# A change to a kernel

A Trainium2 kernel in raw Bass. Each change is traced through the code before it is run; then its result is given, and at the end why.

## The inputs

The reference program's inputs, by name, type and shape:

~~~text
x: float32 [4, 1024, 256]
ctx_1024: float32 [4, 77, 256]
mask_BxSxS2_bk1: bool [4, 1024, 77]
L0_attn_Wq: float32 [256, 256]
L0_attn_bq: float32 [256]
L0_attn_Wk: float32 [256, 256]
L0_attn_bk: float32 [256]
L0_attn_Wv: float32 [256, 256]
L0_attn_bv: float32 [256]
L0_attn_Wo: float32 [256, 256]
L0_attn_bo: float32 [256]
L0_attn_W_cross: float32 [16, 16, 16]
L0_attn_shift_weights: float32 [16, 8]
L0_attn_gate: float32 [16]
L0_xattn_Wq: float32 [256, 256]
L0_xattn_Wk: float32 [256, 256]
L0_xattn_Wv: float32 [256, 256]
L0_xattn_Wo: float32 [256, 256]
L0_ffn_w_gate: int32 [768, 256]
L0_ffn_w_up: int32 [768, 256]
L0_ffn_w_down: int32 [256, 768]
~~~

## The kernel

This version passes the check below. Parts that the changes do not touch are left out, as marked.

~~~python
from contextlib import ExitStack
import concourse.bass as bass
from concourse import mybir
F32 = mybir.dt.float32
F32R = mybir.dt.float32r
BF16 = mybir.dt.bfloat16
I32 = mybir.dt.int32
U8 = mybir.dt.uint8
ALU = mybir.AluOpType
ACT = mybir.ActivationFunctionType
AX = mybir.AxisListType.X
P = 128
NEG = -1.0e30
EPS = 1e-5
HG = 4
SLOTS = 6
Q_RUNS = ((0, 0, 3), (3, 0, 2), (5, 0, 1))
K_RUNS = ((0, 0, 3), (3, 1, 2), (5, 2, 1))
def need(eng, semaphore, count):
    if count > 0:
        eng.wait_ge(semaphore, count)
def program(nc, x, ctx_t, mask_t, Wq, bq, Wk_t, bk, Wv_t, bv, Wo_t, bo, W_cross, shift_w, gate,
            xWq, xWk, xWv, xWo, gate_t, up_t, down_t, out):
    B, S, D = x.shape
    S2 = ctx_t.shape[2]
    H, HD = W_cross.shape[0], W_cross.shape[1]
    MS = shift_w.shape[1]
    HID = gate_t.shape[1]
    KT = D // P
    HT = HID // P
    CH = 512
    J = CH // P
    G = B * H // HG
    GB = H // HG
    HP = P // HD
    SK = 80
    R = SLOTS * HD
    RM = R + 2
    MR = 96
    VW = 2 * HD
    VC = HD + 1
    NKT = S // P
    NB = 3
    SCALE = float(HD) ** -0.5
    WSCALE = 1.0 / 127.0
    NCH = B * S // CH
    DT = S * H // P
    assert (D, HD, S, S2 <= SK, HG * VW, NCH) == (256, 16, 1024, True, P, 2 * B)
    def dram(name, shape, dt):
        return nc.dram_tensor(name, shape, dt, kind="Internal").ap()
# ... lines 51 to 59 left out
    with root:
        side = ["left"]
        def sb(scope, name, shape, dt=F32):
            return scope.enter_context(nc.sbuf_tensor(name, shape, dt, side=side[0]))
        def sem(name):
            return root.enter_context(nc.semaphore(name))
        def sems(name, n):
            return [sem(f"{name}{i}") for i in range(n)]
        bank = [root.enter_context(nc.psum_tensor(f"bank{i}", [P, 512], F32)) for i in range(8)]
        s_phase = sem("s_phase")
        def arrive(eng):
            eng.drain().then_inc(s_phase, 1)
        def barrier(eng, n):
            arrive(eng)
            eng.wait_ge(s_phase, 5 * n)
# ... lines 75 to 88 left out
        vx = sb(root, "vx", [SK, B, H, VC])
        NSUM = J + 7
        def moments(v, s_sum, c, src, stat, mom, ve, sign=1.0):
            for j in range(J):
                nc.vector.bn_stats(stat[:, j], src[:, j]).then_inc(s_sum, 1)
            v.wait_ge(s_sum, NSUM * c + J)
            even, odd = stat[:, :, 1], stat[:, :, 4]
# ... lines 96 to 103 left out
            nc.vector.tensor_tensor(ve, mom[:, 4], mom[:, 5], ALU.add).then_inc(s_sum, 1)
        def cut_products(dst, terms):
            n = 0
            for a, b in terms:
                for i, j in ((0, 0), (0, 1), (1, 0)):
                    mm = nc.tensor.matmul(dst, a[:, i], b[:, j], start=(n == 0), stop=(n == 3 * len(terms) - 1))
                    n += 1
            return mm
# ... lines 112 to 187 left out
        TB, QKB, VB = (0, 1), (2, 3, 4, 5), (6, 7)
        FOLD, CTXK, CTXV = (4, 5), (6, 7), (2, 3)
        FOLDB = bank[FOLD[1]][:, D:D + KT]
        N_SMALL = 2 + KT
        def part_at(n, part):
            return 2 - part if n < KT else part
        def qkv_sync(sp):
# ... lines 195 to 214 left out
            for dst, src in ((wo, Wo_t), (xwq, xWq), (xwo, xWo)):
                sp.dma_start(dst[:], src.rearrange("(t p) n -> p t n", p=P)).then_inc(s_later, 16)
            sp.dma_start(bo_b[:], bo.rearrange("(a n) -> a n", a=1).to_broadcast([P, D])).then_inc(s_later, 16)
            def chunk(c):
# ... lines 219 to 244 left out
        def qkv_gpsimd(g):
# ... lines 246 to 262 left out
            def weight_low(raw, w, which):
                g.wait_ge(s_wh, which + 1)
                nc.gpsimd.tensor_tensor(w[:, 1], raw[:], w[:, 0].bitcast(F32), ALU.subtract).then_inc(s_kl, 1)
            nc.gpsimd.memset(kp[:], 0.0).then_inc(s_con, 1)
            power1(g, 0)
            nc.gpsimd.memset(vx[:], 0.0).then_inc(s_con, 1)
            g.wait_ge(s_con, 2)
            nc.gpsimd.memset(vx[0:S2, :, :, HD:VC], 1.0).then_inc(s_con, 1)
            weight_low(n_k, wk, 0)
            weight_low(n_v, wv, 1)
# ... lines 273 to 293 left out
            def low(c, n):
                g.wait_ge(s_m, 4 * c + n + 1)
                nc.gpsimd.tensor_tensor(parts[:, c % 2, n, part_at(n, 2)], rest[:, n], parts[:, c % 2, n, part_at(n, 1)],
                                        ALU.subtract).then_inc(s_lo, 1)
# ... lines 298 to 305 left out
        def power1(g, c):
            g.wait_ge(s_sum, NSUM * (c + 1))
            need(g, s_xn, J * (c - 1))
            nc.gpsimd.tensor_tensor(rstd[:, c % 2], ve[:, c % 2], mhalf[:], ALU.pow).then_inc(s_pow, 1)
            g.wait_ge(s_pow, c + 1)
            nc.gpsimd.tensor_tensor(negm[:, c % 2], mom[:, c % 2, 0], rstd[:, c % 2], ALU.mult).then_inc(s_nm, 1)
        def qkv_vector(v):
            def stats1(c):
                v.wait_ge(ldx[c], 16)
                need(v, s_nm, c - 1)
                moments(v, s_sum, c, xres[:, c], stat[:, c % 2], mom[:, c % 2], ve[:, c % 2], -1.0)
            def turned_low(c):
                for k in range(KT):
                    v.wait_ge(s_xh, KT * c + k + 1)
                    nc.vector.tensor_tensor(xnt[:, c % 2, 1, k], bank[TB[k]][:], xnt[:, c % 2, 0, k].bitcast(F32),
                                            ALU.subtract).then_inc(s_xt, 1)
            def split(c, n):
                u = c % 2
                v.wait_ge(s_hi, 4 * c + n + 1)
                need(v, s_lo, 4 * (c - 1) + n + 1)
                nc.vector.scalar_tensor_tensor(rest[:, n], bank[QKB[n]][:], qkb[:, n // KT, n % KT:n % KT + 1],
                                               parts[:, u, n, part_at(n, 0)], ALU.add, ALU.subtract).then_inc(s_r, 1)
# ... lines 328 to 397 left out
            def view(w):
                return w.rearrange("(t p) n -> p t n", p=P)
# ... lines 400 to 405 left out
            def normalise1(c):
                u = c % 2
                a.wait_ge(s_nm, c + 1)
                need(a, s_tr, KT * (c - 1))
                for j in range(J):
                    nc.scalar.activation(xn[:, u, j], xres[:, c, j], ACT.Identity, scale=rstd[:, u, j:j + 1],
                                         bias=negm[:, u, j:j + 1]).then_inc(s_xn, 1)
# ... lines 413 to 417 left out
            def turned(c):
                need(a, s_vm, 2 * (c - 1))
                for k in range(KT):
                    a.wait_ge(s_tr, KT * c + k + 1)
                    nc.scalar.activation(xnt[:, c % 2, 0, k], bank[TB[k]][:], ACT.Identity).then_inc(s_xh, 1)
# ... lines 423 to 439 left out
            def high(c, n):
                a.wait_ge(s_qk, 4 * c + n + 1)
                nc.scalar.activation(parts[:, c % 2, n, part_at(n, 0)], bank[QKB[n]][:], ACT.Identity,
                                     bias=qkb[:, n // KT, n % KT:n % KT + 1]).then_inc(s_hi, 1)
            def middle(c, n):
                a.wait_ge(s_r, 4 * c + n + 1)
                nc.scalar.activation(parts[:, c % 2, n, part_at(n, 1)], rest[:, n], ACT.Identity).then_inc(s_m, 1)
# ... lines 447 to 461 left out
        def qkv_tensor(t):
            def turn(c):
                t.wait_ge(s_xn, J * (c + 1))
                for k in range(KT):
                    need(t, s_xt, KT * (c - 1) + k + 1)
                    for j in range(J):
                        m = nc.tensor.transpose(bank[TB[k]][:, j * P:(j + 1) * P],
                                                xn[:, c % 2, j, k * P:(k + 1) * P], ident[:])
                    m.then_inc(s_tr, 1)
            def values(c, w):
                need(t, s_ve, 2 * (c - 1) + w + 1)
                if c == 0:
                    t.wait_ge(s_kp, 3 * KT)
                for i in range(2):
                    tok = slice((2 * w + i) * P, (2 * w + i + 1) * P)
                    m = cut_products(bank[VB[w]][:, i * D:(i + 1) * D],
                                     [(xnt[:, c % 2, :, k, tok], wv[:, :, k]) for k in range(KT)])
                m.then_inc(s_vm, 1)
# ... lines 480 to 545 left out
        NST = len(st_units)
# ... lines 547 to 552 left out
        NMX = len(ring)
        NPS, LAG, LATE = 16, 3, 3
        MXB, STB, PVB = (0, 1, 2), (3, 4, 5), (6, 7)
        NMB, NSB = len(MXB), len(STB)
        plan, at = [], 0
# ... lines 558 to 568 left out
        def place_self(scope, n):
            for i in range(len(stq), len(stq) + n):
                stq.append(sb(scope, f"stq{i}", [P, 2, HG, 512], BF16))
                stk.append(sb(scope, f"stk{i}", [P, HG, S], BF16))
                va.append(sb(scope, f"va{i}", [P, NKT, VC, HG]))
# ... lines 574 to 581 left out
        NLD = 2 * len(Q_RUNS) + len(K_RUNS) + 1
# ... lines 583 to 594 left out
        NOUT = 16 * (HG + 1)
# ... lines 596 to 612 left out
        def self_sync(sp):
            def maxima(g, c):
                sp.wait_ge(s_mxe, g * NMX + ring.index(("t", c)) + 1)
                sp.dma_start(stq[g % NB][R:RM, c].rearrange("a h q -> a (h q)"),
                             mrow[:, g % 2, c]).then_inc(md[g % 2][c], 16)
            def store(g):
                b, i = g // GB, g % GB
                sp.wait_ge(s_u, 2 * g + 2)
                for h in range(HG):
                    row = HD * (HG * (i % 2) + h)
                    sp.dma_start(oall[row:row + HD, b, i // 2],
                                 u_out[h * VW:h * VW + HD, g % 2]).then_inc(us[g % 2], 16)
                rows = S // DT * HG
                sp.dma_start(den[rows * i:rows * (i + 1), b],
                             u_out[HD:P:VW, g % 2].rearrange("a (c t) -> a c t", t=DT)).then_inc(us[g % 2], 16)
            maxima(0, 0)
            for g in range(G):
# ... lines 630 to 643 left out
        def self_gpsimd(g):
            g.wait_ge(s_later, 16 * 4)
            for c in range(NCH):
                for j in range(J):
                    nc.gpsimd.tensor_tensor(xres[:, c, j], xres[:, c, j], bo_b[:], ALU.add).then_inc(s_xb, 1)
            power2(g, 0)
            power2(g, 1)
        def self_vector(v, first):
            def item(g, n):
                kind, m = ring[n]
                N = g * NMX + n
                src = bank[MXB[N % NMB]]
                v.wait_ge(s_mxf, N + 1)
                if kind == "t":
                    nc.vector.tensor_copy(mrow[:, g % 2, m], src[0:32, 0:P // 2].bitcast(BF16)).then_inc(s_mxe, 1)
                    return
                half, k, r, h0, hb, _, w, _ = mx_units[m]
                nc.vector.tensor_reduce(pm[:, k, h0:h0 + hb, r],
                                        src[:, 0:hb * w].rearrange("p (h w) -> p h w", h=hb),
                                        AX, ALU.max).then_inc(s_mxe, 1)
                if m == n_half - 1 or m == len(mx_units) - 1:
                    parts_of_max(g, half, N)
            def parts_of_max(g, c, N):
                v.wait_ge(s_mxe, N + 1)
                m = pm[:, c].rearrange("p h r -> p (h r)")
                if c:
                    nc.vector.tensor_tensor(mxv[:], m, pm[:, 2].rearrange("p h r -> p (h r)"), ALU.max).then_inc(s_cmb, 1)
                    v.wait_ge(s_cmb, 3 * g + 2)
                    m = mxv[:]
                nc.vector.tensor_copy(mt[:, c, 0], m).then_inc(s_cmb, 1)
                v.wait_ge(s_cmb, 3 * g + (3 if c else 1))
                nc.vector.tensor_tensor(mt[:, c, 1], m, mt[:, c, 0], ALU.subtract).then_inc(s_mt, 1)
# ... lines 676 to 688 left out
        def self_scalar(a):
            def outputs(g, c):
                if c == 0:
                    need(a, us[g % 2], NOUT * (g // 2))
                a.wait_ge(s_pv, g * NST + half_end[c])
                nc.scalar.activation(u_out[:, g % 2, c * 512:(c + 1) * 512], bank[PVB[c]][:],
                                     ACT.Identity).then_inc(s_u, 1)
            for i in range(2, NB):
                load_self(a, i)
            for g in range(G):
                for u, (half, kt, h0, hb, q0, n, diag) in enumerate(st_units):
                    U = g * NST + u
# ... lines 701 to 708 left out
            outputs(G - 1, 1)
        def self_tensor(t, first):
            def maxima(g, n):
                i, N = g % NB, g * NMX + n
                kind, m = ring[n]
                dst = bank[MXB[N % NMB]]
                if n == 0:
                    t.wait_ge(ld[i], 16 * NLD * (g // NB + 1))
                need(t, s_mxe, N + 1 - NMB)
                if kind == "t":
                    t.wait_ge(s_mt, 2 * g + m + 1)
                    nc.tensor.transpose(dst[0:32, 0:P // 2].bitcast(BF16),
                                        mt[:, m].rearrange("p t m -> p (t m)"), identb[:]).then_inc(s_mxf, 1)
                    return
                half, k, r, h0, hb, k0, w, diag = mx_units[m]
                for h in range(hb):
                    mm = nc.tensor.matmul(dst[:, h * w:(h + 1) * w],
                                          stq[i][0:R, half, h0 + h, r * P:(r + 1) * P],
                                          stk[i][0:R, h0 + h, k0:k0 + w],
                                          start=(h == 0), stop=not diag, skip_group_check=True)
                if diag:
                    mm = nc.tensor.matmul(dst[:, 0:hb * w].rearrange("p (h w) -> p h w", h=hb)[:, :, w - P:w],
                                          identb[:], tri_q[:, 0:hb], start=False, stop=True, skip_group_check=True)
                mm.then_inc(s_mxf, 1)
            def scores(g, u):
                i, U = g % NB, g * NST + u
# ... lines 735 to 745 left out
                if diag:
                    mm = nc.tensor.matmul(dst[:, 0:hb * n].rearrange("p (h n) -> p h n", h=hb)[:, :, 0:P],
                                          identb[:], tri_k[:, 0:hb], start=False, stop=True, skip_group_check=True)
                mm.then_inc(s_st, 1)
            def products(g, s):
                half, kt, first, end, fresh, last, q0, n, hb = sets[s]
                if fresh:
                    need(t, s_u, 2 * g + half - 1)
                t.wait_ge(s_ex, g * NST + end)
                for h in range(HG):
                    mm = nc.tensor.matmul(bank[PVB[half]][h * VW:h * VW + VC, q0:512], va[g % NB][:, kt, :, h],
                                          prob[:, (g * NST + first + h // hb) % NPS, (h % hb) * n:(h % hb + 1) * n],
                                          start=fresh, stop=last)
                mm.then_inc(s_pv, end - first)
            if first:
                for n in range(NMX - 1):
# ... lines 762 to 765 left out
            for g in range(G):
                for what, which, ahead in plan:
# ... lines 768 to 773 left out
                    elif what == "p" and g + ahead >= 0:
                        products(g + ahead, which)
                    elif what == "r" and g + ahead < G:
                        maxima(g + ahead, which)
            for s in range(len(sets)):
                if joint_end[s] - 1 > NST - 1 - LAG:
# ... lines 780 to 794 left out
        cs_hi = sem("c_hi")
        cs_r = sem("c_r")
        cs_m = sem("c_m")
        cs_lo = sem("c_lo")
        cso = sems("c_so", 2)
        OB, QB, BB, EB = (0, 1), (4, 5), (6, 7), 2
        TB2 = (2, 3)
        N_EARLY = 3
        def store_shares(sp, b):
            sp.wait_ge(s_rd, 5 * (b + 1))
            sp.dma_start(rd3[b].rearrange("c h (k t) -> (h k) c t", t=DT), r3[:, b % 2]).then_inc(s_rs, 16)
        def load_shares(sp, b):
            sp.wait_ge(s_rs, 16 * (b + 1))
            sp.dma_start(rd[:, b], rd3[b].rearrange("c h s -> (c h) s")).then_inc(s_rl, 16)
# ... lines 809 to 822 left out
        def spread(t, c, k):
            b, u = c // 2, c % 2
            t.wait_ge(s_rl, 16 * (b + 1))
            n = KT * c + k
            need(t, s_on, n if c < N_EARLY else n - 1)
            nc.tensor.matmul(bank[EB if c < N_EARLY else BB[k]][:], sel[:, k], rd[:, b, u * CH:(u + 1) * CH],
                             start=True, stop=True).then_inc(s_bc, 1)
        def quotients(v, c, k):
            b, u = c // 2, c % 2
            v.wait_ge(s_bc, KT * c + k + 1)
            o = oall[:, b, k, u * CH:(u + 1) * CH]
            nc.vector.tensor_tensor(o, bank[EB if c < N_EARLY else BB[k]][:], o, ALU.mult).then_inc(s_on, 1)
        def project2(t, c):
            t.wait_ge(s_on, KT * (c + 1))
            for w in range(2):
                need(t, s_x1, 2 * (c - 1) + w + 1)
                for i in range(2):
                    for k in range(KT):
                        mm = nc.tensor.matmul(bank[OB[w]][:, i * D:(i + 1) * D],
                                              oall[:, c // 2, k, (c % 2) * CH + (2 * w + i) * P:(c % 2) * CH + (2 * w + i + 1) * P], wo[:, k],
                                              start=(k == 0), stop=(k == KT - 1))
                mm.then_inc(s_pj, 1)
        def sums2(v, c):
            u = c % 3
            v.wait_ge(s_xb, J * (c + 1))
            for w in range(2):
                v.wait_ge(s_pj, 2 * c + w + 1)
                x_ = xres[:, c, 2 * w:2 * w + 2].rearrange("p j d -> p (j d)")
                nc.vector.tensor_tensor(x_, bank[OB[w]][:], x_, ALU.add).then_inc(s_x1, 1)
            v.wait_ge(s_x1, 2 * c + 2)
            need(v, cs_nm, c - 2)
            moments(v, cs_sum, c, xres[:, c], cstat[:, u], cmom[:, u], cve[:, u], -1.0)
        def power2(g, c):
            u = c % 3
            g.wait_ge(cs_sum, NSUM * (c + 1))
            need(g, cs_xn, J * (c - 2))
            nc.gpsimd.tensor_tensor(crstd[:, u], cve[:, u], mhalf[:], ALU.pow).then_inc(cs_pow, 1)
            g.wait_ge(cs_pow, c + 1)
            nc.gpsimd.tensor_tensor(cneg[:, u], cmom[:, u, 0], crstd[:, u], ALU.mult).then_inc(cs_nm, 1)
        self_early = {}
        def early(at, fn):
            self_early[at] = fn
        early(8, lambda t: spread(t, 0, 0))
        early(10, lambda t: spread(t, 0, 1))
# ... lines 867 to 872 left out
        EARLY = self_early
        def mid_early_vector(v):
            for c in range(2):
                for k in range(KT):
                    quotients(v, c, k)
                sums2(v, c)
            for k in range(KT):
                quotients(v, 2, k)
        def mid_sync(sp):
            def store_queries(c, n):
                b, u = c // 2, c % 2
                sp.wait_ge(cs_lo, KT * c + n + 1)
                sp.dma_start(xq3[b, n, :, :, u * CH:(u + 1) * CH].rearrange("c p s -> p c s"),
                             cparts[:, u, n]).then_inc(cso[u], 16)
            load_keys(sp)
            for c in range(NCH):
                for n in range(KT):
                    store_queries(c, n)
                if c == 0:
                    store_shares(sp, B - 1)
                    load_shares(sp, B - 1)
                    load_later(sp)
                if c in (3, 4, 5):
                    for w in range(2):
                        sp.wait_ge(cso[w], 16 * KT)
                    load_cross(sp, c - 3)
            for w in range(2):
                sp.wait_ge(cso[w], 16 * KT * B)
        def mid_gpsimd(g):
            def low(c, n):
                g.wait_ge(cs_m, KT * c + n + 1)
                nc.gpsimd.tensor_tensor(cparts[:, c % 2, n, 2], crest[:, n], cparts[:, c % 2, n, 1],
                                        ALU.subtract).then_inc(cs_lo, 1)
            power2(g, 2)
            for c in range(NCH):
                for n in range(KT):
                    low(c, n)
                if c + 3 < NCH:
                    power2(g, c + 3)
            g.wait_ge(cs_lo, KT * NCH)
        def mid_vector(v):
            def split(c, n):
                v.wait_ge(cs_hi, KT * c + n + 1)
                need(v, cs_lo, KT * (c - 1) + n + 1)
                nc.vector.scalar_tensor_tensor(crest[:, n], bank[QB[n]][:], SCALE, cparts[:, c % 2, n, 0],
                                               ALU.mult, ALU.subtract).then_inc(cs_r, 1)
            for k in range(KT):
                quotients(v, 3, k)
            sums2(v, 2)
            for c in range(NCH):
                for n in range(KT):
                    split(c, n)
                if c + 4 < NCH:
                    for k in range(KT):
                        quotients(v, c + 4, k)
                if c + 3 < NCH:
                    sums2(v, c + 3)
                if c == 0:
                    shares(v, B - 1)
        def mid_scalar(a):
            def normalise(c):
                a.wait_ge(cs_nm, c + 1)
                need(a, cs_tr, KT * (c - 1))
                for j in range(J):
                    nc.scalar.activation(cxn[:, c % 2, j], xres[:, c, j], ACT.Identity,
                                         scale=crstd[:, c % 3, j:j + 1],
                                         bias=cneg[:, c % 3, j:j + 1]).then_inc(cs_xn, 1)
            def turned(c):
                need(a, cs_q, KT * (c - 1))
                for k in range(KT):
                    a.wait_ge(cs_tr, KT * c + k + 1)
                    nc.scalar.activation(cxnt[:, c % 2, k], bank[TB2[k]][:], ACT.Identity).then_inc(cs_xt, 1)
            def middle(c, n):
                a.wait_ge(cs_r, KT * c + n + 1)
                nc.scalar.activation(cparts[:, c % 2, n, 1], crest[:, n], ACT.Identity).then_inc(cs_m, 1)
            normalise(0)
# ... lines 949 to 963 left out
        def mid_tensor(t):
            def turn(c):
                t.wait_ge(cs_xn, J * (c + 1))
                for k in range(KT):
                    need(t, cs_xt, KT * (c - 1) + k + 1)
                    for j in range(J):
                        mm = nc.tensor.transpose(bank[TB2[k]][:, j * P:(j + 1) * P],
                                                 cxn[:, c % 2, j, k * P:(k + 1) * P], ident[:])
                    mm.then_inc(cs_tr, 1)
            project2(t, 2)
            turn(0)
            t.wait_ge(s_u, 2 * G)
            for k in range(KT):
                spread(t, 3, k)
            for c in range(NCH):
                t.wait_ge(cs_xt, KT * (c + 1))
                for n in range(KT):
                    need(t, cs_r, KT * (c - 1) + n + 1)
                    for k in range(KT):
                        mm = nc.tensor.matmul(bank[QB[n]][:], xwq[:, k, n * P:(n + 1) * P], cxnt[:, c % 2, k],
                                              start=(k == 0), stop=(k == KT - 1))
                    mm.then_inc(cs_q, 1)
                if c + 4 < NCH:
                    for k in range(KT):
                        spread(t, c + 4, k)
                if c + 1 < NCH:
                    turn(c + 1)
                if c + 3 < NCH:
                    project2(t, c + 3)
            t.wait_ge(cs_xt, KT * NCH)
            t.wait_ge(cs_r, KT * NCH)
        NST2, NPS2, LAG2, AHEAD, LATE2 = 2 * HG, 8, 3, 2, 2
        def cross_items(g):
            todo = [[] for u in range(NST2)]
            b, i = g // GB - 1, g % GB
            if b >= 0 and i == 2:
                todo[5].append(("s", 2 * b, 0))
                todo[6].append(("s", 2 * b, 1))
                todo[7].append(("o", 2 * b, 0))
            if b >= 0 and i == 3:
                todo[0].append(("o", 2 * b, 1))
                todo[1].append(("s", 2 * b + 1, 0))
                todo[2].append(("s", 2 * b + 1, 1))
                todo[4].append(("o", 2 * b + 1, 0))
                todo[6].append(("o", 2 * b + 1, 1))
            if g + AHEAD - 1 < G:
                todo[LATE2].append(("t", g + AHEAD - 1, 1))
            if g + AHEAD < G:
                ring = maxima_of(g + AHEAD)
                for n, item in enumerate(ring):
                    todo[LATE2 + n * (NST2 - LATE2) // len(ring)].append(item)
            return todo
        def maxima_of(g):
            return [("m", g, m) for m in range(6)] + [("t", g, 0)] + [("m", g, m) for m in range(6, 8)]
        lead2 = []
        for g in range(AHEAD):
            lead2 += maxima_of(g)
            if g + 1 < AHEAD:
                lead2.append(("t", g, 1))
        steps2 = [cross_items(g) for g in range(G)]
        order2 = lead2 + [item for step in steps2 for due in step for item in due]
        place2 = {item: n for n, item in enumerate(order2)}
        NMX2 = len(order2)
        N_LATE = NCH - 2
        plan2 = []
        for u in range(NST2):
            plan2.append(("s", u, 0))
            plan2 += [("p", half, -1) for half in range(2) if HG * (half + 1) - 1 == NST2 + u - LAG2]
            plan2 += [("p", half, 0) for half in range(2) if HG * (half + 1) - 1 == u - LAG2]
            plan2.append(("r", u, 0))
        xld = sems("d_ld", GB)
        s_kx = sem("d_kx")
        s_mu = sem("d_mu")
        s_mk = sem("d_mk")
        xs_set = sem("d_set")
        xs_mxf = sem("d_mxf")
        xs_mxe = sem("d_mxe")
        xs_cmb = sem("d_cmb")
        xs_mt = sem("d_mt")
        xmd = [sems(f"d_md{i}", 2) for i in range(2)]
        xs_st = sem("d_st")
        xs_ex = sem("d_ex")
        xs_pv = sem("d_pv")
# ... lines 1047 to 1049 left out
        NPC, PW = 4, KT * HID // 4
        s_ff = sem("d_ff")
        s_fl = sem("d_fl")
        def load_keys(sp):
            sp.wait_ge(s_u, 2 * G)
            for slot, first, number in K_RUNS:
                for o in range(KT):
                    sp.dma_start(xstk[HD * slot:HD * (slot + number), o * HP:(o + 1) * HP]
                                 .rearrange("p h b s -> p h (b s)"),
                                 xk3[o, first:first + number].rearrange("c (r h) s -> (c r) h s", h=HP)).then_inc(s_kx, 16)
            sp.dma_start(mku[0:S2], mask_t).then_inc(s_mu, 16)
        def load_later(sp):
            sp.wait_ge(s_pad, 2)
            sp.dma_start(mk[S2:MR].rearrange("p b s -> p (b s)").rearrange("p (n s) -> p n s", s=512),
                         ones[S2:MR, None, :].to_broadcast([MR - S2, B * S // 512, 512])).then_inc(xs_set, 16)
            sp.dma_start(xstk[R:RM].rearrange("p h b s -> p (h b s)").rearrange("p (n s) -> p n s", s=512),
                         minus[:, None, :].to_broadcast([2, H * B * SK // 512, 512])).then_inc(xs_set, 16)
        def load_weight(sp, n):
            if n == 2:
                sp.wait_ge(s_fl, NPC)
            src = (gate_t, up_t, down_t)[n]
            sp.dma_start(iw[:, n % 2].rearrange("p (t n) -> p t n", n=src.shape[1]),
                         src.rearrange("(t p) n -> p t n", p=P)).then_inc(s_iw[n], 16)
        def piece(w, j):
            return w.rearrange("p t n -> p (t n)")[:, j * PW:(j + 1) * PW]
        def ffn_weight_high(a, x):
            n, j = x // NPC, x % NPC
            a.wait_ge(s_iw[n], 16)
            i = iw[:, n % 2, j * PW:(j + 1) * PW]
            nc.scalar.activation(i.bitcast(F32), i, ACT.Identity, scale=WSCALE).then_inc(s_ff, 1)
            a.wait_ge(s_ff, 2 * x + 1)
            nc.scalar.activation(piece((wg, wu, wd)[n][:, 0], j), i.bitcast(F32), ACT.Identity).then_inc(s_ff, 1)
        def ffn_weight_low(g, x):
            n, j = x // NPC, x % NPC
            w = (wg, wu, wd)[n]
            g.wait_ge(s_ff, 2 * x + 2)
            nc.gpsimd.tensor_tensor(piece(w[:, 1], j), iw[:, n % 2, j * PW:(j + 1) * PW].bitcast(F32),
                                    piece(w[:, 0], j).bitcast(F32), ALU.subtract).then_inc(s_fl, 1)
        def masks(a):
            a.wait_ge(s_mu, 16)
            nc.scalar.activation(mk[0:S2], mku[0:S2], ACT.Identity).then_inc(s_mk, 1)
        def load_cross(sp, g):
            b, i = g // GB, g % GB
            for slot, first, number in Q_RUNS:
                for c in range(2):
                    sp.dma_start(xstq[i][HD * slot:HD * (slot + number), c],
                                 xq3[b, i // 2, first:first + number, :, c * 512:(c + 1) * 512]
                                 .rearrange("c (r h) s -> (c r) h s", h=HP)
                                 [:, HG * (i % 2):HG * (i % 2 + 1)]).then_inc(xld[i], 16)
        def cross_sync(sp, first):
            def maxima(g, c):
                sp.wait_ge(xs_mxe, place2["t", g, c] + 1)
                sp.dma_start(xstq[g % GB][R:RM, c].rearrange("a h q -> a (h q)"),
                             xmrow[:, g % 2, c]).then_inc(xmd[g % 2][c], 16)
            if first:
                maxima(0, 0)
                maxima(0, 1)
                maxima(1, 0)
                return
            for g in range(G):
                b, i = g // GB - 1, g % GB
                if g + GB - 1 < G:
                    need(sp, xs_st, g * NST2)
                    load_cross(sp, g + GB - 1)
                if g + 1 < G:
                    maxima(g + 1, 1)
                if g:
                    store_sums3(sp, g - 1)
                if b >= 0 and i == 1:
                    store_shares3(sp, b)
                if g + AHEAD < G:
                    maxima(g + AHEAD, 0)
                if g in (0, 3, 7):
                    load_weight(sp, (0, 3, 7).index(g))
                if b >= 0 and i == 1:
                    load_shares3(sp, b)
            store_sums3(sp, G - 1)
        def cross_gpsimd(g):
            for x in range(3 * NPC):
                ffn_weight_low(g, x)
            power3(g, 0)
        def cross_vector(v, first):
            def item(N):
                kind, g, m = order2[N]
                src = bank[MXB[N % NMB]]
                v.wait_ge(xs_mxf, N + 1)
                if kind == "t":
                    nc.vector.tensor_copy(xmrow[:, g % 2, m], src[0:32, 0:P // 2].bitcast(BF16)).then_inc(xs_mxe, 1)
                elif kind == "s":
                    o = sums_of(g, m)
                    nc.vector.tensor_tensor(o, src[:], o, ALU.mult).then_inc(xs_mxe, 1)
                elif kind == "o":
                    x_ = xres[:, g, 2 * m:2 * m + 2].rearrange("p j d -> p (j d)")
                    nc.vector.tensor_tensor(x_, src[:], x_, ALU.add).then_inc(xs_mxe, 1)
                else:
                    half, r = m // 4, m % 4
                    nc.vector.tensor_reduce(xpm[:, half, :, r], src[:, 0:HG * SK].rearrange("p (h w) -> p h w", h=HG),
                                            AX, ALU.max).then_inc(xs_mxe, 1)
                    if r == 3:
                        v.wait_ge(xs_mxe, N + 1)
                        top = xpm[:, half].rearrange("p h r -> p (h r)")
                        nc.vector.tensor_copy(xmt[:, half, 0], top).then_inc(xs_cmb, 1)
                        v.wait_ge(xs_cmb, 2 * g + half + 1)
                        nc.vector.tensor_tensor(xmt[:, half, 1], top, xmt[:, half, 0], ALU.subtract).then_inc(xs_mt, 1)
            if first:
                for N in range(len(lead2)):
                    item(N)
                return
            N = len(lead2)
            for g in range(G):
                b, i = g // GB - 1, g % GB
                for u, due in enumerate(steps2[g]):
                    if b >= 0 and i == 1 and u == 4:
                        shares3(v, b)
                    for _ in due:
                        item(N)
                        N += 1
                if g == G - 3:
                    moments3(v, 0)
                if g == G - 2:
                    normalise3(v, 0)
        def cross_scalar(a):
            def outputs(g, c):
                if c == 0:
                    need(a, xus[g % 2], NOUT * (g // 2))
                a.wait_ge(xs_pv, g * NST2 + HG * (c + 1))
                nc.scalar.activation(xu[:, g % 2, c * 512:(c + 1) * 512], bank[PVB[c]][:],
                                     ACT.Identity).then_inc(xs_u, 1)
            for g in range(G):
                for u in range(NST2):
                    U = g * NST2 + u
                    a.wait_ge(xs_st, U + 1)
                    need(a, xs_pv, U + 1 - NPS2)
                    nc.scalar.activation(xprob[:, U % NPS2], bank[STB[U % NSB]][0:SK, :], ACT.Exp).then_inc(xs_ex, 1)
                    if u == NST2 - 1:
                        outputs(g, 0)
                    if g and u == LAG2:
                        outputs(g - 1, 1)
                    if u == NST2 - 2 and 1 <= g <= 3 * NPC:
                        ffn_weight_high(a, g - 1)
            outputs(G - 1, 1)
        def cross_tensor(t, first):
            def item(N):
                kind, g, m = order2[N]
                i, b = g % GB, g // GB
                dst = bank[MXB[N % NMB]]
                if kind == "m" and m == 0:
                    t.wait_ge(xld[i], 32 * len(Q_RUNS) * (b + 1))
                need(t, xs_mxe, N + 1 - NMB)
                if kind == "s":
                    t.wait_ge(s_rl2, 16 * (g // 2 + 1))
                    nc.tensor.matmul(dst[:], sel[:, m], shares_of(g), start=True, stop=True).then_inc(xs_mxf, 1)
                    return
                if kind == "o":
                    t.wait_ge(xs_mxe, place2["s", g, KT - 1] + 1)
                    project3(dst, g, m).then_inc(xs_mxf, 1)
                    return
                if kind == "t":
                    t.wait_ge(xs_mt, 2 * g + m + 1)
                    nc.tensor.transpose(dst[0:32, 0:P // 2].bitcast(BF16),
                                        xmt[:, m].rearrange("p t m -> p (t m)"), identb[:]).then_inc(xs_mxf, 1)
                    return
                for h in range(HG):
                    nc.tensor.matmul(dst[:, h * SK:(h + 1) * SK], xstq[i][0:R, m // 4, h, m % 4 * P:(m % 4 + 1) * P],
                                     xstk[0:R, i * HG + h, b], start=(h == 0), stop=False, skip_group_check=True)
                nc.tensor.matmul(dst[:, 0:HG * SK], mk[:, b, m * P:(m + 1) * P], negid[:].rearrange("k h l -> k (h l)"),
                                 start=False, stop=True, skip_group_check=True).then_inc(xs_mxf, 1)
            def scores(g, u):
# ... lines 1218 to 1221 left out
                need(t, xs_ex, U + 1 - NSB)
                dst = bank[STB[U % NSB]]
                q = slice(half * 512, half * 512 + 512)
                at = (i * HG + h) * B * SK + b * SK
                cols = min(P, H * B * SK - at)
                nc.tensor.matmul(dst[0:cols, :], xstk[:].rearrange("p h b s -> p (h b s)")[0:RM, at:at + cols],
                                 xstq[i][0:RM, half, h], start=True, stop=False, skip_group_check=True)
                nc.tensor.matmul(dst[0:cols, :], negid[:].rearrange("k h l -> k (h l)")[:, 0:cols], mk[:, b, q],
                                 start=False, stop=True, skip_group_check=True).then_inc(xs_st, 1)
            def products(g, half):
                i, b = g % GB, g // GB
                need(t, xs_u, 2 * g + half - 1)
                t.wait_ge(xs_ex, g * NST2 + HG * (half + 1))
                for h in range(HG):
                    mm = nc.tensor.matmul(bank[PVB[half]][h * VW:h * VW + VC, :], vx[:, b, i * HG + h],
                                          xprob[:, (g * NST2 + half * HG + h) % NPS2], start=True, stop=True)
                mm.then_inc(xs_pv, HG)
            if first:
                t.wait_ge(s_kx, 16 * KT * len(K_RUNS))
                t.wait_ge(s_mk, 1)
                t.wait_ge(xs_set, 32)
                for N in range(len(lead2)):
                    item(N)
                return
            N = len(lead2)
            for g in range(G):
                for what, which, ahead in plan2:
                    if what == "s":
                        scores(g, which)
                    elif what == "p" and g + ahead >= 0:
                        products(g + ahead, which)
                    elif what == "r":
# ... lines 1254 to 1280 left out
        def store_sums3(sp, g):
            b, i = g // GB, g % GB
            if i == 0 and b >= 2:
                sp.wait_ge(xs_mxe, place2["o", 2 * (b - 2) + 1, 1] + 1)
            sp.wait_ge(xs_u, 2 * g + 2)
            for h in range(HG):
                row = HD * (HG * (i % 2) + h)
                sp.dma_start(oall2[row:row + HD, b % 2, i // 2],
                             xu[h * VW:h * VW + HD, g % 2]).then_inc(xus[g % 2], 16)
            rows = S // DT * HG
            sp.dma_start(den2[rows * i:rows * (i + 1), b % 2],
                         xu[HD:P:VW, g % 2].rearrange("a (c t) -> a c t", t=DT)).then_inc(xus[g % 2], 16)
        def store_shares3(sp, b):
            sp.wait_ge(s_rd2, 5 * (b + 1))
            sp.dma_start(xrd3[b].rearrange("c h (k t) -> (h k) c t", t=DT), xr3[:, b % 2]).then_inc(s_rs2, 16)
        def load_shares3(sp, b):
            sp.wait_ge(s_rs2, 16 * (b + 1))
            sp.dma_start(rd2[:, b % 2], xrd3[b].rearrange("c h s -> (c h) s")).then_inc(s_rl2, 16)
# ... lines 1299 to 1312 left out
        def sums_of(c, k):
            return oall2[:, c // 2 % 2, k, c % 2 * CH:(c % 2 + 1) * CH]
        def shares_of(c):
            return rd2[:, c // 2 % 2, c % 2 * CH:(c % 2 + 1) * CH]
        def project3(dst, c, w):
            for i in range(2):
                for k in range(KT):
                    mm = nc.tensor.matmul(dst[:, i * D:(i + 1) * D], sums_of(c, k)[:, (2 * w + i) * P:(2 * w + i + 1) * P],
                                          xwo[:, k], start=(k == 0), stop=(k == KT - 1))
            return mm
        def power3(g, c):
            g.wait_ge(es_sum, NSUM * (c + 1))
            need(g, es_xn, J * (c - 1))
            nc.gpsimd.tensor_tensor(erstd[:, c % 2], eve[:, c % 2], mhalf[:], ALU.pow).then_inc(es_pow, 1)
        def moments3(v, c):
            if c < N_LATE:
                v.wait_ge(xs_mxe, place2["o", c, 1] + 1)
            else:
                v.wait_ge(es_x2, 2 * (c - N_LATE) + 2)
            moments(v, es_sum, c, xres[:, c], estat[:, c % 2], emom[:, c % 2], eve[:, c % 2])
        def normalise3(v, c):
            u = c % 2
            v.wait_ge(es_pow, c + 1)
            need(v, es_tr, KT * (c - 1))
            for j in range(J):
                nc.vector.tensor_scalar(exn[:, u, j], xres[:, c, j], emom[:, u, 0, j:j + 1], erstd[:, u, j:j + 1],
                                        ALU.subtract, ALU.mult).then_inc(es_xn, 1)
        LATE_AT = (1, 2)
        def ffn_sync(sp):
            store_shares3(sp, B - 1)
            load_shares3(sp, B - 1)
            for c in range(NCH):
                sp.wait_ge(es_yo, 2 * c + 2)
                sp.dma_start(ov[c], yo[:, c % 2]).then_inc(yd[c % 2], 16)
            for u in range(2):
                sp.wait_ge(yd[u], 16 * B)
        def ffn_gpsimd(g):
            def hidden_low(c, h):
                g.wait_ge(es_hh, HT * c + h + 1)
                nc.gpsimd.tensor_tensor(ht[:, c % 2, 1, h], hf[:, h % 2], ht[:, c % 2, 0, h].bitcast(F32),
                                        ALU.subtract).then_inc(es_hl, 1)
# ... lines 1354 to 1367 left out
            def hidden(c, h):
                if h == 0:
                    need(v, es_y, 2 * (c - 1))
                v.wait_ge(es_sg, HT * c + h + 1)
                need(v, es_hl, HT * c + h - 1)
                nc.vector.tensor_tensor(hf[:, h % 2], bank[5 + 2 * (h % 2)][:], sg[:, h % 2], ALU.mult).then_inc(es_h, 1)
                v.wait_ge(es_h, HT * c + h + 1)
                nc.vector.tensor_copy(ht[:, c % 2, 0, h], hf[:, h % 2]).then_inc(es_hh, 1)
            def turned_low(c):
                for k in range(KT):
                    v.wait_ge(es_xh, KT * c + k + 1)
                    nc.vector.tensor_tensor(exnt[:, c % 2, 1, k], bank[TB2[k]][:], exnt[:, c % 2, 0, k].bitcast(F32),
                                            ALU.subtract).then_inc(es_xt, 1)
            def quotients3(x):
                for k in range(KT):
                    v.wait_ge(es_bc, KT * x + k + 1)
                    o = sums_of(N_LATE + x, k)
                    nc.vector.tensor_tensor(o, bank[TB2[k]][:], o, ALU.mult).then_inc(es_on, 1)
            def sums3(x):
                for w in range(2):
                    v.wait_ge(es_op, 2 * x + w + 1)
                    x_ = xres[:, N_LATE + x, 2 * w:2 * w + 2].rearrange("p j d -> p (j d)")
                    nc.vector.tensor_tensor(x_, bank[OB[w]][:], x_, ALU.add).then_inc(es_x2, 1)
# ... lines 1391 to 1424 left out
            def turned(c):
                need(a, es_gu, HT * (c - 1))
                for k in range(KT):
                    a.wait_ge(es_tr, KT * c + k + 1)
                    nc.scalar.activation(exnt[:, c % 2, 0, k], bank[TB2[k]][:], ACT.Identity).then_inc(es_xh, 1)
            def silu(c, h):
                a.wait_ge(es_gu, HT * c + h + 1)
                need(a, es_h, HT * c + h - 1)
                nc.scalar.activation(sg[:, h % 2], bank[4 + 2 * (h % 2)][:], ACT.Silu).then_inc(es_sg, 1)
# ... lines 1434 to 1446 left out
        def ffn_tensor(t):
            def turn(c):
                t.wait_ge(es_xn, J * (c + 1))
                for k in range(KT):
                    need(t, es_xt, KT * (c - 1) + k + 1)
                    for j in range(J):
                        mm = nc.tensor.transpose(bank[TB2[k]][:, j * P:(j + 1) * P],
                                                 exn[:, c % 2, j, k * P:(k + 1) * P], ident[:])
                    mm.then_inc(es_tr, 1)
            def gate_up(c, h):
                if h == 0:
                    t.wait_ge(es_xt, KT * (c + 1))
                need(t, es_h, HT * c + h - 1)
                for w_, o in ((wg, 4), (wu, 5)):
                    mm = cut_products(bank[o + 2 * (h % 2)][:],
                                      [(w_[:, :, k, h * P:(h + 1) * P], exnt[:, c % 2, :, k]) for k in range(KT)])
                mm.then_inc(es_gu, 1)
            def spread3(x):
                t.wait_ge(s_rl2, 16 * B)
                for k in range(KT):
                    nc.tensor.matmul(bank[TB2[k]][:], sel[:, k], shares_of(N_LATE + x), start=True, stop=True).then_inc(es_bc, 1)
            def down(c):
                t.wait_ge(es_hl, HT * (c + 1))
                if c in LATE_AT:
                    t.wait_ge(es_x2, 2 * c)
                for w in range(2):
                    need(t, es_yo, 2 * (c - 1) + w + 1)
                    for i in range(2):
                        tok = slice((2 * w + i) * P, (2 * w + i + 1) * P)
                        mm = cut_products(bank[OB[w]][:, i * D:(i + 1) * D],
                                          [(ht[:, c % 2, :, h, tok], wd[:, :, h]) for h in range(HT)])
                    mm.then_inc(es_y, 1)
            def down_part(c, h):
                if h == 0:
                    t.wait_ge(es_yo, 2 * c)
                t.wait_ge(es_hl, HT * c + h + 1)
                for w in range(2):
# ... lines 1484 to 1489 left out
                    if h == HT - 1:
                        mm.then_inc(es_y, 1)
            t.wait_ge(s_fl, 3 * NPC)
            t.wait_ge(xs_mxe, NMX2)
# ... lines 1494 to 1564 left out
        xu = sb(cross_left, "xu", [P, 2, S])
# ... lines 1566 to 1578 left out
            def _(sp):
                qkv_sync(sp)
                barrier(sp, 1)
                self_sync(sp)
                mid_sync(sp)
                arrive(sp)
                cross_sync(sp, True)
                sp.wait_ge(s_phase, 10)
                cross_sync(sp, False)
                ffn_sync(sp)
                barrier(sp, 3)
            @block.gpsimd
            def _(g):
                qkv_gpsimd(g)
                barrier(g, 1)
                self_gpsimd(g)
                mid_gpsimd(g)
                barrier(g, 2)
                cross_gpsimd(g)
                ffn_gpsimd(g)
                barrier(g, 3)
# ... lines 1600 to 1614 left out
            def _(a):
                qkv_scalar(a)
                barrier(a, 1)
                self_scalar(a)
                mid_scalar(a)
                barrier(a, 2)
                cross_scalar(a)
                ffn_scalar(a)
                barrier(a, 3)
# ... lines 1624 to 1637 left out
def kernel(**inputs):
# ... lines 1639 to 1643 left out
    def rows_first(w):
        a = w.reshape(w.shape[:-1] + (-1, P // hd, hd))
        return np.swapaxes(a, -1, -2).reshape(w.shape)
# ... lines 1647 to 1671 left out
    for name, a in laid:
        a = np.ascontiguousarray(a)
        arrays[name] = a
        args.append(nc.dram_tensor(name, a.shape, mybir.dt.from_np(a.dtype), kind="ExternalInput").ap())
    out = nc.dram_tensor("out", given["x"].shape, F32, kind="ExternalOutput").ap()
# ... lines 1677 to 1680 left out
~~~

## The check

Each version is built for the chip and then run in the instruction-level simulator with its race detector on. The run must end, and the outputs must be finite and agree with the reference within bounds. A version can fail by a data race, a semaphore race, a deadlock, NaN or inf, wrong values, a read of memory that it has not written, or a refusal by the build. The simulator fills memory that was never written with NaN and refuses most reads of bytes that still belong to an earlier tile.

## Change 1, to the kernel above

~~~diff
--- before.py
+++ after.py
@@ -888,6 +888,8 @@
             for c in range(NCH):
                 for n in range(KT):
                     store_queries(c, n)
+                if c == NCH - 2:
+                    cross_sync(sp, 0)
                 if c == 0:
                     store_shares(sp, B - 1)
                     load_shares(sp, B - 1)
@@ -896,6 +898,8 @@
                     for w in range(2):
                         sp.wait_ge(cso[w], 16 * KT)
                     load_cross(sp, c - 3)
+            cross_sync(sp, 1)
+            cross_sync(sp, 2)
             for w in range(2):
                 sp.wait_ge(cso[w], 16 * KT * B)
         def mid_gpsimd(g):
@@ -921,7 +925,9 @@
             sums2(v, 2)
             for c in range(NCH):
                 for n in range(KT):
+                    cross_vector(v, lead_range(c, n))
                     split(c, n)
+                cross_vector(v, lead_range(c, KT))
                 if c + 4 < NCH:
                     for k in range(KT):
                         quotients(v, c + 4, k)
@@ -983,15 +989,16 @@
                         mm = nc.tensor.matmul(bank[QB[n]][:], xwq[:, k, n * P:(n + 1) * P], cxnt[:, c % 2, k],
                                               start=(k == 0), stop=(k == KT - 1))
                     mm.then_inc(cs_q, 1)
+                    cross_tensor(t, lead_range(c, n))
                 if c + 4 < NCH:
                     for k in range(KT):
                         spread(t, c + 4, k)
                 if c + 1 < NCH:
                     turn(c + 1)
+                cross_tensor(t, lead_range(c, KT))
                 if c + 3 < NCH:
                     project2(t, c + 3)
             t.wait_ge(cs_xt, KT * NCH)
-            t.wait_ge(cs_r, KT * NCH)
         NST2, NPS2, LAG2, AHEAD, LATE2 = 2 * HG, 8, 3, 2, 2
         def cross_items(g):
             todo = [[] for u in range(NST2)]
@@ -1031,6 +1038,12 @@
             plan2 += [("p", half, -1) for half in range(2) if HG * (half + 1) - 1 == NST2 + u - LAG2]
             plan2 += [("p", half, 0) for half in range(2) if HG * (half + 1) - 1 == u - LAG2]
             plan2.append(("r", u, 0))
+        XMXB, XPVB = (0, 1, 6), (2, 7)
+        LEAD_AT = {(NCH - 3, KT): 3, (NCH - 2, 0): 2, (NCH - 2, 1): 2, (NCH - 2, KT): 3, (NCH - 1, 0): 3}
+        def lead_range(c, n):
+            at = sum(LEAD_AT[k] for k in sorted(LEAD_AT) if k < (c, n))
+            return range(at, at + LEAD_AT.get((c, n), 0))
+        N_LEAD = sum(LEAD_AT.values())
         xld = sems("d_ld", GB)
         s_kx = sem("d_kx")
         s_mu = sem("d_mu")
@@ -1096,15 +1109,13 @@
                                  xq3[b, i // 2, first:first + number, :, c * 512:(c + 1) * 512]
                                  .rearrange("c (r h) s -> (c r) h s", h=HP)
                                  [:, HG * (i % 2):HG * (i % 2 + 1)]).then_inc(xld[i], 16)
-        def cross_sync(sp, first):
+        def cross_sync(sp, step):
             def maxima(g, c):
                 sp.wait_ge(xs_mxe, place2["t", g, c] + 1)
                 sp.dma_start(xstq[g % GB][R:RM, c].rearrange("a h q -> a (h q)"),
                              xmrow[:, g % 2, c]).then_inc(xmd[g % 2][c], 16)
-            if first:
-                maxima(0, 0)
-                maxima(0, 1)
-                maxima(1, 0)
+            if step < 3:
+                maxima(step // 2, step % 2)
                 return
             for g in range(G):
                 b, i = g // GB - 1, g % GB
@@ -1131,7 +1142,7 @@
         def cross_vector(v, first):
             def item(N):
                 kind, g, m = order2[N]
-                src = bank[MXB[N % NMB]]
+                src = bank[XMXB[N % NMB]]
                 v.wait_ge(xs_mxf, N + 1)
                 if kind == "t":
                     nc.vector.tensor_copy(xmrow[:, g % 2, m], src[0:32, 0:P // 2].bitcast(BF16)).then_inc(xs_mxe, 1)
@@ -1173,7 +1184,7 @@
                 if c == 0:
                     need(a, xus[g % 2], NOUT * (g // 2))
                 a.wait_ge(xs_pv, g * NST2 + HG * (c + 1))
-                nc.scalar.activation(xu[:, g % 2, c * 512:(c + 1) * 512], bank[PVB[c]][:],
+                nc.scalar.activation(xu[:, g % 2, c * 512:(c + 1) * 512], bank[XPVB[c]][:],
                                      ACT.Identity).then_inc(xs_u, 1)
             for g in range(G):
                 for u in range(NST2):
@@ -1192,7 +1203,7 @@
             def item(N):
                 kind, g, m = order2[N]
                 i, b = g % GB, g // GB
-                dst = bank[MXB[N % NMB]]
+                dst = bank[XMXB[N % NMB]]
                 if kind == "m" and m == 0:
                     t.wait_ge(xld[i], 32 * len(Q_RUNS) * (b + 1))
                 need(t, xs_mxe, N + 1 - NMB)
@@ -1233,7 +1244,7 @@
                 need(t, xs_u, 2 * g + half - 1)
                 t.wait_ge(xs_ex, g * NST2 + HG * (half + 1))
                 for h in range(HG):
-                    mm = nc.tensor.matmul(bank[PVB[half]][h * VW:h * VW + VC, :], vx[:, b, i * HG + h],
+                    mm = nc.tensor.matmul(bank[XPVB[half]][h * VW:h * VW + VC, :], vx[:, b, i * HG + h],
                                           xprob[:, (g * NST2 + half * HG + h) % NPS2], start=True, stop=True)
                 mm.then_inc(xs_pv, HG)
             if first:
~~~

### Trace

1. The diff in order.
 - `mid_sync`: calls `cross_sync(sp, 0)` at c == NCH-2, then `cross_sync(sp, 1)` and `cross_sync(sp, 2)`, before the final `cso` waits. Touches xs_mxe, xmrow, xstq and xmd.
 - `mid_vector`: `cross_vector(v, lead_range(c, n))` before each `split`, and another with KT after them. Touches xs_mxf, xs_mxe, xpm and xmt.
 - `mid_tensor`: `cross_tensor(t, lead_range(c, n))` after each `cs_q` increment and one with KT after `turn`. The final `t.wait_ge(cs_r, KT * NCH)` goes.
 - New names: XMXB = (0, 1, 6), XPVB = (2, 7), LEAD_AT, `lead_range`, N_LEAD.
 - `cross_sync`: parameter `first` becomes `step`, with the test `step < 3`.
 - `cross_vector`, `cross_scalar`, `cross_tensor`: MXB and PVB become XMXB and XPVB.

2. Constants. The assert gives D = 256 and HD = 16, so KT = 2. NCH = 2·B = 8 follows if B = 4; the steps below need only that NCH is at least 4. With KT = 2, the keys of LEAD_AT at NCH = 8 are (5,2):3, (6,0):2, (6,1):2, (6,2):3, (7,0):3, a sum of 13. `lead_range(5, 2)` is range(0, 3), `lead_range(6, 0)` is range(3, 5), `lead_range(7, 0)` is range(10, 13). The slices are contiguous. For any (c, n) outside the keys the `.get` default is 0: `lead_range(0, 0)` is range(0, 0), `lead_range(7, 1)` is range(13, 13). Both are empty.

3. Are the names defined when used? `lead_range` is a local of `program`, defined below `mid_vector` but above the blocks that call it. The same holds for `cross_vector` and `cross_tensor`. No name fault follows.

4. How does `cross_vector` treat a range? Its signature is still `def cross_vector(v, first)`, and its body, printed whole, is unchanged apart from the bank: `if first: for N in range(len(lead2)): item(N); return`, otherwise `N = len(lead2)` and the full loop over g. A nonempty range is true in Python, so range(0, 3) would run every lead item, not three. An empty range is false, so the call at (0, 0) emits the whole cross loop. Neither path reads the bounds of the range.

5. The length of lead2. `maxima_of(g)` has 6 + 1 + 2 = 9 items. With AHEAD = 2, lead2 is 9 items, then ("t", 0, 1), then 9 items: 19. So the empty-range path starts at N = 19.

6. First trip of `mid_vector`. After `quotients(v, 3, k)` and `sums2(v, 2)`, c = 0 and n = 0, and `cross_vector(v, range(0, 0))` comes before `split(0, 0)`. `steps2[0]` has its first items at u = 2: ("t", 1, 1), then ("m", 2, 0). Item 19 executes `v.wait_ge(xs_mxf, N + 1)`, that is xs_mxf ≥ 20. No other vector instruction lies between: `shares3` needs b ≥ 0, and for g = 0 b is -1.

7. Can xs_mxf reach 20? Its increments are in `item` of `cross_tensor`, on the tensor queue. `mid_tensor` at c = 0, n = 0 issues the two matmuls into bank[QB[0]], increments cs_q, then calls `cross_tensor(t, range(0, 0))`. Its printed body also tests `if first:`, and goes on to `N = len(lead2)` and the plan2 loop. The lead items 0 to 18 are not emitted here. The dispatch under "r" is in left-out lines, but an item with N = 19 contains `need(t, xs_mxe, N + 1 - NMB)`, that is xs_mxe ≥ 17. xs_mxe is incremented only by `item` on the vector queue, and it is 0.

8. Does another path help? The vector queue waits for xs_mxf ≥ 20 with xs_mxf at 0; the tensor queue cannot issue its first item until xs_mxe reaches 17, with xs_mxe at 0. The Trainium skill's architecture page gives each engine its own instruction stream, synchronised only by semaphores, so no other stream runs these instructions. The left-out `scores` lines (1218 to 1221) can only add earlier stops on the tensor queue; they cannot raise xs_mxe, as every vector `item` lies behind the blocked wait. The two queues wait on each other for ever.

9. Would the tensor queue reach its lead items if the left-out dispatch issued nothing there? The next range calls, (0, 1) and (0, 2), are empty too. Between them stand `need(t, cs_r, KT * (c - 1) + n + 1)`, vacuous at c = 0, then `turn(1)`, and at c = 1 n = 0 `need` asks cs_r ≥ 1. cs_r is incremented only by `split`, behind the vector wait. The first nonempty range is at c = 5. The stop stands under this reading as well.

10. The other queues. Sync: `store_queries(0, 0)` waits `cs_lo` ≥ 1, which needs cs_m, which needs cs_r from `split`. It stops there, before c = 6. Scalar's `middle` waits cs_r and stops too.

11. `cross_sync` independently. The printed sync block still calls `cross_sync(sp, True)` and `cross_sync(sp, False)`. True < 3 gives `maxima(0, 1)` once more, and False is 0, giving `maxima(0, 0)` and a return. The loop over g, with `load_cross(sp, g + GB - 1)`, `store_sums3` and `load_weight`, is now never entered by any printed call. `cross_scalar`'s `ffn_weight_high` waits `s_iw[n]` ≥ 16, which `load_weight` alone posts in printed lines. A second hang waits behind the first.

12. Banks, briefly. XMXB uses 0, 1 and 6; mid uses OB (0, 1), TB2 (2, 3), QB (4, 5) and BB (6, 7). With interleaving, bank 6 would meet `spread` (c ≥ 3, k = 0), whose last use is at c = 3, where it issues `spread(t, 7, k)`, before the first intended lead item at c = 5. Banks 0 and 1 meet `project2(t, 7)`, issued at c = 4, and its reads by `sums2`, which precede the items on the vector queue. The bank choice looks consistent with the intended slices, but those are not what the code emits.

13. Could another fault show first? Scores emitted early on tensor might touch cross buffers before they are loaded; lines of `scores` are left out, so no fault is charged there. The certain fault on every schedule is the circular wait of steps 6 to 9, in the first trip of the mid phase. The forecast is a deadlock: vector at xs_mxf ≥ 20, tensor unable to supply it.

Verdict before the run: it deadlocks (chance of passing: 2 in 100).

### Result

The version deadlocked.

~~~text
DeadlockException: Deadlock detected!
simulate(): machine quiescent with 34 timeline(s) still parked — deadlock:
  core 0 I-16040: parked on SemWait { wait: SyncWait { sync_type: semaphore, id: 184, ant_name: Some("c_q"), wait_mode: sem_ge_imm, wait_value: Some(2), wait_reg: None }, receive_overhead_ns: 8 }
  core 0 I-22078: parked on SemWait { wait: SyncWait { sync_type: semaphore, id: 203, ant_name: Some("d_md00"), wait_mode: sem_ge_imm, wait_value: Some(16), wait_reg: None }, receive_overhead_ns: 29 }
  core 0 I-2963: parked on SemWait { wait: SyncWait { sync_type: semaphore, id: 199, ant_name: Some("d_mxf"), wait_mode: sem_ge_imm, wait_value: Some(20), wait_reg: None }, receive_overhead_ns: 7 }
[cut]
~~~

## Trying a fix

Steps 4 to 8 found it: I-2963 is vector's item 19, parked on d_mxf (xs_mxf) at 20, because an empty range starts the whole loop. I-16040 (c_q, 2) and I-22078 (d_md00, 16) wait downstream; the list is cut. Step 11's sync calls need mending too.

~~~diff
--- before.py
+++ after.py
@@ -1163,6 +1163,7 @@
                         v.wait_ge(xs_cmb, 2 * g + half + 1)
                         nc.vector.tensor_tensor(xmt[:, half, 1], top, xmt[:, half, 0], ALU.subtract).then_inc(xs_mt, 1)
-            if first:
-                for N in range(len(lead2)):
+            if isinstance(first, range) or first:
+                todo = first if isinstance(first, range) else range(N_LEAD, len(lead2))
+                for N in todo:
                     item(N)
                 return
@@ -1248,9 +1249,12 @@
                                           xprob[:, (g * NST2 + half * HG + h) % NPS2], start=True, stop=True)
                 mm.then_inc(xs_pv, HG)
-            if first:
-                t.wait_ge(s_kx, 16 * KT * len(K_RUNS))
-                t.wait_ge(s_mk, 1)
-                t.wait_ge(xs_set, 32)
-                for N in range(len(lead2)):
+            if isinstance(first, range) or first:
+                todo = first if isinstance(first, range) else range(N_LEAD, len(lead2))
+                if 0 in todo:
+                    t.wait_ge(s_kx, 16 * KT * len(K_RUNS))
+                    t.wait_ge(s_mk, 1)
+                    t.wait_ge(xs_set, 32)
+                    t.wait_ge(s_x1, 2 * NCH)
+                for N in todo:
                     item(N)
                 return
@@ -1503,4 +1507,5 @@
             t.wait_ge(s_fl, 3 * NPC)
             t.wait_ge(xs_mxe, NMX2)
+            t.wait_ge(xs_u, 2 * G)
             turn(0)
             gate_up(0, 0)
@@ -1594,7 +1599,6 @@
                 mid_sync(sp)
                 arrive(sp)
-                cross_sync(sp, True)
                 sp.wait_ge(s_phase, 10)
-                cross_sync(sp, False)
+                cross_sync(sp, 3)
                 ffn_sync(sp)
                 barrier(sp, 3)
~~~

Ranges emit 13 items; the likely True calls in left-out blocks emit items 13 to 18, and step 3 runs sync's loop. Waiting s_x1 at 16 orders sums2(7) before banks 0 and 1 are rewritten; xs_u at 2 * G guards bank 2. Both counts are reachable. Risks: the left-out place of masks(a), buffer scopes of xpm, xmt and xmrow, and arrival order around cross_sync(sp, 2). Chance of passing: 77 in 100.

The patched version passed the check.

The run confirms that the patched version passes; it was not run on a chip. The patch cures the stop and keeps the interleaving and the new banks. It also adds tensor's waits on `s_x1` and `xs_u`. The text before the patch calls I-22078 (`d_md00`, 16) downstream; it is more likely tensor's own stop and so part of the circle. Sync posts `d_md00` only in `maxima(0, 0)`, which waits for vector's items, and vector waits for tensor's. For bank 2 alone, 2 * G - 1 would do. No run tested either wait alone. The `True` calls that should emit items 13 to 18 were guessed from left-out lines; the pass supports them.

## Why change 1 failed

A `range` passed for a flag acts only through its truth value: an empty one takes the false path, a nonempty one the true path, and its bounds do nothing unless the body reads them. The rule comes from Python and the printed bodies. Before the change the printed calls passed only True or False, and mid made none. A chip would hang too (not run): the hang page of the Trainium skill names unsatisfiable semaphore waits as a cause.

The trace in hindsight. The forecast of a deadlock was right, and steps 4 to 6 decided it.

Step 10, "Scalar's `middle` waits cs_r and stops too", is likely false: the printed waits on `cs_q` are scalar's, and the message shows one parked at 2. Where scalar stops rests on left-out lines of `mid_scalar`.

Step 7's stop at `xs_mxe` ≥ 17 is correct arithmetic, but tensor's likely stop comes earlier, at `d_md00` in the left-out lines of `scores`; step 8 allowed for that. Step 9 was a fallback that the result makes needless.

Step 11's second hang is real in the printed code, though it was not run alone; the patched version passes 3 to `cross_sync` and so enters the loop.

Step 12's "looks consistent" is not shown for banks 0 and 1. That the `sums2` reads precede the items on the vector queue does not hold back the tensor queue, and tensor's printed waits on `s_x1` before the first three lead items reach only 14 at NCH = 8 (in `project2(t, 7)`), while `sums2(7)` posts 15 and 16. The patched version adds one, at 2 * NCH; no run tested it alone. The step also misses bank 2: XPVB makes it an output bank, `outputs(G - 1, 0)` reads it, and the `turn(0)` of `ffn_tensor` writes it with no printed wait for that read. The patched version's wait on `xs_u` supplies the order.

To carry over. When a call starts passing a range or step where a flag was passed, check that the called body reads it, and evaluate its truth for the empty range and for the old True and False callers.
